# A change to a kernel

A Trainium2 kernel in Tile. Each change is traced through the code before it is run; then its result is given, and at the end why.

## The inputs

From the reference program:

~~~python
kernel_name = 'mk_sandwich_d1_jaxref_r4_25b501'
~~~

The reference program's inputs, by name, type and shape:

~~~text
L0_attn_hidden_states: float32 [16, 512, 256]
L0_attn_Wq: float32 [256, 256]
L0_attn_bq: float32 [256]
L0_attn_Wk: float32 [256, 256]
L0_attn_bk: float32 [256]
L0_attn_Wv: float32 [256, 256]
L0_attn_bv: float32 [256]
L0_ffn_ln_gamma: float32 [256]
L0_ffn_ln_beta: float32 [256]
L0_ffn_abel_w: float32 [256, 256]
L0_ffn_abel_b: float32 [256]
L0_ffn_moe_gate_w: float32 [256, 8]
L0_ffn_moe_gate_b: float32 [8]
L0_ffn_ew1: float32 [8, 256, 512]
L0_ffn_eb1: float32 [8, 512]
L0_ffn_ew2: float32 [8, 512, 256]
L0_ffn_eb2: float32 [8, 256]
L0_ffn_gens: float32 [3, 256, 256]
L0_ffn_gc_w: float32 [512, 1]
L0_ffn_gc_b: float32 [1]
~~~

## The kernel

This version passes the check below. Parts that the changes do not touch are left out, as marked.

~~~python
import math
from contextlib import ExitStack
import concourse.bass as bass
import concourse.tile as tile
from concourse import bass_isa, mybir
from concourse._compat import with_exitstack
from concourse.masks import make_identity
F32 = mybir.dt.float32
I32 = mybir.dt.int32
BF16 = mybir.dt.bfloat16
AF = mybir.ActivationFunctionType
ALU = mybir.AluOpType
AX = mybir.AxisListType
PSUM = bass.MemoryType.PSUM
P = 128
B, S, D = 16, 512, 256
H, HD, BLK = 16, 16, 64
NG = H // 4
E, HID = 8, 512
G = 256
PAGES = 2 * B * S // G + E - 1
ROW = D + 3
NOWHERE = 1 << 20
W = D + 1
NROT = 3
EPS = 1e-5
TAYLOR = 15
HALVINGS = 2
MOST_NORM = 8.0
MOST_HALVINGS = 100
BIG = 2.0**96
FAR = 2.0**80
ORDER = [1, 2, 0, 7, 3, 4, 5, 6]
MEET = [[(0, 320)], [(0, 512)], [(64, 448)], [(128, 256), (320, 512)]]
MET = [sum(hi - lo for lo, hi in runs) for runs in MEET]
PACKS = [
# ... lines 37 to 40 left out
BESIDE = ["pcpcc", "rpcceed", "ppcPpd", "rcpd", "cpcd", "cpPddd", "Pccrdd", "PccPcdd"]
BESIDE_BEFORE_LAST = [*BESIDE[:-1], "cccddc"]
BESIDE_LAST = ["eedcccc", "rcddc", "rc", "cccd", "ccccdddd", "rddcdd", "cr", ""]
LAST = "cllllrclrclrlrwwwwwwlllcwwllllcclwwwwllwlllcccccc" + 19 * "w" + 8 * "l"
EARLY_TURNS = 31
MOST = 68
KNOWN = 32
RUNS = [(0, 0, 1, 2), (1, 0, 0, 1), (1, 64, 7, 1), (2, 0, 3, 2), (3, 0, 5, 2)]
@with_exitstack
def kernel_body(ctx: ExitStack, tc: tile.TileContext, a: dict, out: bass.AP):
    nc = tc.nc
    x = a["x"]
    ENG = mybir.EngineType
    keep = ctx.enter_context(tc.tile_pool(name="keep", bufs=1))
    ident = keep.tile([P, P], F32, name="ident")
    make_identity(nc, ident)
    halves = keep.tile([P, 2, 4], F32, name="halves")
# ... lines 58 to 60 left out
    rot = keep.tile([P, 2, W], F32, name="rot")
    left = keep.tile([P, 1], I32, name="left")
    opened = keep.tile([P, 1], I32, name="opened")
    small_rows = keep.tile([P, NROT, 3, 2], F32, name="small_rows")
    sums = keep.tile([P, B * 4, H], F32, name="sums")
    spread = keep.tile([P, B, 2, 4], F32, name="spread")
    power = keep.tile([P, B, 2, 4], F32, name="power")
    above = keep.tile([P, B, 4], F32, name="above")
    whose = [
        keep.tile([1, n], I32, name=f"whose{i}")
        for i, n in enumerate((KNOWN, MOST - KNOWN, PAGES - MOST))
    ]
    gamma, beta = (keep.tile([P, 2], F32, name=n) for n in ("gamma", "beta"))
    gcw = [keep.tile([P, D], F32, name=f"gcw{i}") for i in range(2)]
    gcb = keep.tile([P, 1], F32, name="gcb")
    def constants():
        nc.sync.dma_start(gamma, a["gamma"])
        nc.sync.dma_start(beta, a["beta"])
        for i in range(2):
            nc.sync.dma_start(gcw[i], a["gcw"][i * D : (i + 1) * D].partition_broadcast(P))
        nc.sync.dma_start(gcb, a["gcb"].partition_broadcast(P))
    dram = ctx.enter_context(tc.tile_pool(name="dram", bufs=1, space=bass.MemoryType.DRAM))
    slots_d = dram.tile([PAGES * G, ROW], F32, name="slots_d")
    made_d = dram.tile([2 * B * S, W], F32, name="made_d")
    x1_d = dram.tile([B, P, 4, D], F32, name="x1_d")
    lin_d = dram.tile([B, P, 4, D], F32, name="lin_d")
    eb2r_d = dram.tile([E, W], F32, name="eb2r_d")
    stored = {}
    def scattered(key, inst, behind=None):
        tc.declare_no_dep(inst.ins, group=key, reason="no row is stored twice, or once it is read")
        tc.add_to_no_dep_group(key, inst.ins)
        stored.setdefault(key, []).append(inst.ins.name)
        if behind is not None:
            waits(inst, behind)
    def waits(inst, name):
        tc.add_manual_dep(
            inst.ins,
            name,
            mybir.DependencyInfo(mybir.DependencyClass.Sync, mybir.DependencyReason.DATA),
            reason="reads or overwrites what that stored",
        )
    def gathered(key, inst, until=None):
        for name in stored[key][:until]:
            waits(inst, name)
        tc.add_to_no_dep_group(key, inst.ins)
    def asked(slots, i):
        lo, hi = ((0, KNOWN), (KNOWN, MOST), (MOST, PAGES))[i]
        first = slots_d.bitcast(I32).rearrange("(n g) c -> n g c", g=G)[lo:hi, 0, D + 2]
        gathered(slots, nc.sync.dma_start(whose[i], first.unsqueeze(0)))
    def place(b, t, store=False, part=slice(0, 4)):
        for c, p0, blk, n in RUNS:
            if not part.start <= c < part.stop:
                continue
            here = t[p0 : p0 + n * BLK, c, :]
            there = (out if store else x)[b, blk * BLK : (blk + n) * BLK, :]
            nc.sync.dma_start(*((there, here) if store else (here, there)))
    def generators(rp):
        ga = rp.tile([P, NROT, 2, D], F32, name="ga")
        nc.sync.dma_start(ga, a["gens"].rearrange("g (k p) c -> p g k c", p=P))
        gt = rp.tile([P, NROT, 2, D], F32, name="gt")
        nc.sync.dma_start(gt, a["gens_t"].rearrange("g (k p) c -> p g k c", p=P))
        eb2t = rp.tile([P, 2, E], F32, name="eb2t")
        nc.sync.dma_start(eb2t, a["eb2_t"].rearrange("(k p) e -> p k e", p=P))
        return ga, gt, eb2t
    def unit(rp):
        eye = rp.tile([P, 2, D], F32, name="eye")
        nc.gpsimd.memset(eye, 0.0)
        for k in range(2):
            nc.gpsimd.tensor_copy(eye[:, k, k * P : (k + 1) * P], ident)
        return eye
    def halvings(rp, ga):
        rows = rp.tile([P, NROT, 2], F32, name="rowsums")
        nc.vector.tensor_reduce(rows, ga, AX.X, ALU.add, apply_absolute_value=True)
        rowmax = rp.tile([P, NROT], F32, name="rowmax")
        nc.vector.tensor_reduce(rowmax, rows, AX.X, ALU.max)
        norm = rp.tile([P, NROT], F32, name="norm")
        nc.gpsimd.partition_all_reduce(norm, rowmax, P, bass_isa.ReduceOp.max)
        expo = rp.tile([P, NROT], I32, name="expo")
# ... lines 139 to 141 left out
        more = rp.tile([P, NROT], I32, name="more")
# ... lines 143 to 145 left out
    def product(ps, lhs_t, rhs):
        for m in range(2):
            for k in range(2):
                nc.tensor.matmul(
                    ps[:, m, :],
                    lhs_t[:, k, m * P : (m + 1) * P],
                    rhs[:, k, :],
                    start=k == 0,
                    stop=k == 1,
                )
    def turned(rps, tag, x):
        ps = rps.tile([P, 2, D], F32, tag=tag, name="flip")
        for k in range(2):
            for m in range(2):
                nc.tensor.transpose(
                    ps[:, m, k * P : (k + 1) * P], x[:, k, m * P : (m + 1) * P], ident
                )
        return ps
    def rotated(rp, rps, tag, eb2t, ps, copy=nc.vector.tensor_copy):
        copy(rot[:, :, 0:D], ps)
        for k in range(2):
            junk = rp.tile([P, D], F32, name="junk")
# ... lines 168 to 171 left out
        ps = rps.tile([E, W], F32, tag=tag, name="eb2ps")
        for k in range(2):
            nc.tensor.matmul(ps, eb2t[:, k, :], rot[:, k, :], start=k == 0, stop=k == 1)
        eb2r = rp.tile([E, W], F32, name="eb2r")
        nc.vector.tensor_copy(eb2r, ps)
        nc.sync.dma_start(eb2r_d, eb2r)
    def rotations(rp, rps, tag, got, late):
        ga, gt, eb2t = got
        a2, a3, a3t, y = (rp.tile([P, 2, D], F32, name=n) for n in ("a2", "a3", "a3t", "y"))
        coef = [1.0 / math.factorial(n) for n in range(TAYLOR + 1)]
        def copy(dst, ps):
            (nc.scalar.copy if late else nc.vector.tensor_copy)(dst, ps)
        def multiplied(lhs_t, rhs):
            ps = rps.tile([P, 2, D], F32, tag=tag, name="power")
            product(ps, lhs_t, rhs)
            return ps
        def third(dst, n, x):
            nc.vector.tensor_scalar(dst, x, coef[n + 1], None, ALU.mult)
            nc.vector.scalar_tensor_tensor(dst, a2, coef[n + 2], dst, ALU.mult, ALU.add)
            for k in range(2):
                own = dst[:, k, k * P : (k + 1) * P]
                nc.vector.scalar_tensor_tensor(own, ident, coef[n], own, ALU.mult, ALU.add)
        def tested(g, i, x, most):
            rows = small_rows[:, g, i, :]
            nc.vector.tensor_reduce(rows, x, AX.X, ALU.add, apply_absolute_value=True)
            nc.vector.tensor_scalar(rows, rows, most, None, ALU.is_le)
# ... lines 198 to 242 left out
    def any_rotations():
        with tc.tile_pool(name="rots", bufs=1) as rp, tc.tile_pool(
            name="rotps", bufs=2, space=PSUM
        ) as rps:
# ... lines 247 to 249 left out
            expo = rp.tile([P, NROT], I32, name="scale_e")
            nc.vector.tensor_scalar(expo, more, -1.0, 127.0 - HALVINGS, ALU.mult, ALU.add)
            scale = rp.tile([P, NROT], I32, name="scale")
            nc.vector.tensor_scalar(scale, expo, 23, None, ALU.logical_shift_left)
            scale = scale.bitcast(F32)
            xx = rp.tile([P, NROT, 2, D], F32, name="xx")
            xt = rp.tile([P, NROT, 2, D], F32, name="xt")
# ... lines 257 to 262 left out
            for n in range(TAYLOR - 1, 0, -1):
                for g in range(NROT):
                    ps = rps.tile([P, 2, D], F32, tag="a", name="horner")
# ... lines 266 to 271 left out
            def square(g):
                ps = rps.tile([P, 2, D], F32, tag="a", name="sq")
                product(ps, xt[:, g], xx[:, g])
                ps_t = rps.tile([P, 2, D], F32, tag="b", name="sq_t")
                product(ps_t, xx[:, g], xt[:, g])
                nc.vector.tensor_copy(xx[:, g], ps)
                nc.scalar.copy(xt[:, g], ps_t)
# ... lines 279 to 285 left out
            ps = rps.tile([P, 2, D], F32, tag="a", name="r12")
            product(ps, xt[:, 1], xx[:, 2])
            nc.vector.tensor_copy(xx[:, 1], ps)
            ps = rps.tile([P, 2, D], F32, tag="a", name="r012")
# ... lines 290 to 292 left out
    def norms(pool, src, n):
        mv = pool.tile([P, 4, 2], F32, tag="mv", name="mv")
        for c in range(n):
            moments(pool, mv, src(c), c)
        return mv, deviations(pool, mv, n)
    def moments(pool, mv, src, c):
        st = pool.tile([P, 6], F32, tag="st", name="st")
        nc.vector.bn_stats(st, src)
        nc.vector.bn_aggr(mv[:, c, :], st)
    def deviations(pool, mv, n):
        rs = pool.tile([P, 4], F32, tag="rs", name="rs")
        nc.vector.tensor_scalar(rs[:, :n], mv[:, :n, 1], EPS, None, ALU.add)
        nc.gpsimd.tensor_tensor(rs[:, :n], rs[:, :n], neghalf[:, :n], ALU.pow)
        return rs
    def normed(dst, src, mv, rs, c):
        nc.vector.tensor_scalar(
            dst, src, mv[:, c, 0:1], rs[:, c : c + 1], ALU.subtract, ALU.mult
        )
    def flipped(pool, src, k):
        ps = pool.tile([P, 4, P], F32, tag="m", name="flip")
        for c in range(4):
            nc.tensor.transpose(ps[:, c, :], src[:, c, k * P : (k + 1) * P], ident)
        return ps.rearrange("p c t -> p (c t)")
    def met(c):
        at = 0
        for lo, hi in MEET[c]:
            yield slice(lo, hi), slice(at, at + hi - lo)
            at += hi - lo
    def attention(lowered, slots, ffn):
        att = ctx.enter_context(ExitStack())
        one = att.enter_context(tc.tile_pool(name="one", bufs=1))
        small = att.enter_context(tc.tile_pool(name="small", bufs=6))
        xp = att.enter_context(tc.tile_pool(name="xp", bufs=4))
        rt = att.enter_context(tc.tile_pool(name="route", bufs=1))
        ps_m = att.enter_context(tc.tile_pool(name="ps_m", bufs=3, space=PSUM))
        early = ctx.enter_context(ExitStack())
        right = {"side": "right"}
        first = early.enter_context(tc.tile_pool(name="first", bufs=1, **right))
        qk = early.enter_context(tc.tile_pool(name="qk", bufs=6, **right))
        pp = early.enter_context(tc.tile_pool(name="probs", bufs=8, **right))
        ps_s = early.enter_context(tc.tile_pool(name="ps_s", bufs=2, space=PSUM, **right))
        ps_o = early.enter_context(tc.tile_pool(name="ps_o", bufs=1, space=PSUM, **right))
        added = [first.tile([P, NG, S], F32, name=f"added_{n}") for n in "qk"]
        def weight(name, cols):
            t = first.tile([P, 2, cols], F32, name=name)
            nc.scalar.dma_start(t, a[name].rearrange("(k p) c -> p k c", p=P))
            return t
        def const(name, shape, src, queue=nc.scalar):
            t = one.tile(shape, F32, name=name)
            queue.dma_start(t, src)
            return t
        xs = {}
        def load(b):
            xs[b] = xp.tile([P, 4, D], F32, name="x")
            place(b, xs[b])
# ... lines 348 to 356 left out
        for name in ("row_q", "row_k"):
            row[name] = pp.tile([P, 2, S], F32, tag="p", name=name)
# ... lines 359 to 361 left out
        warm = one.tile([P, 1], F32, name="warm")
# ... lines 363 to 373 left out
        for i in range(2):
            v = first.tile([P, 4, H, 32], F32, name=f"vals{i}")
            vals.append(v)
        def blank(v):
            nc.gpsimd.memset(v, 0.0)
            nc.gpsimd.memset(v[:, :, :, HD : HD + 1], 1.0)
        def add_rows():
            for t, name, bias in zip(added, ("row_q", "row_k"), (bq, bk)):
                for g in range(NG):
                    own = bias[:, g : g + 1]
                    less = (own, ALU.add, ALU.subtract)
                    if name == "row_q" or lowered:
                        less = (None, ALU.add)
                    nc.vector.tensor_scalar(t[:, g, :], row[name][:, g % 2, :], own, *less)
        tops = []
        for i in range(4 if lowered else 0):
            t = one.tile([P, 4, P], F32, name=f"tops{i}")
# ... lines 391 to 393 left out
        def project(b):
            mv = small.tile([P, 4, 2], F32, tag="mv", name="mv")
# ... lines 396 to 401 left out
            h = one.tile([P, 4, D], F32, name="h")
# ... lines 403 to 405 left out
            ht = one.tile([P, 2, S], F32, name="ht")
# ... lines 407 to 409 left out
            hk = one.tile([P, 2, S], F32, name="hk")
            def queries_or_keys(u, i):
                kept, w, src = ((qs, wq, ht), (ks, wk, hk))[i]
                ps = ps_m.tile([P, S], F32, tag="m", name="proj")
# ... lines 414 to 421 left out
                for odd in range(2):
                    g = 2 * u + odd
                    t = qk.tile([P, S], F32, tag="qk"[i], name="qk")
# ... lines 425 to 428 left out
            def values(c):
                ps = ps_m.tile([P, D], F32, tag="m", name="projv")
# ... lines 431 to 462 left out
        def largest(b, g):
            q, k = qs[b, g], ks[b, g]
            top = tops[(b * NG + g) % 4]
            for c in range(4):
                for two_heads in range(2):
                    ps = ps_s.tile([P, 2, S], F32, tag="s", name="score")
# ... lines 469 to 483 left out
        def scores(b, g, pack):
            q, k = qs[b, g], ks[b, g]
            ps = [ps_s.tile([P, 2, S], F32, tag="s", name="score") for _ in range(2)]
# ... lines 487 to 496 left out
            for i in range(2):
                pr = pp.tile([P, 2, S], F32, tag="p", name="prob")
# ... lines 499 to 501 left out
        def weigh(b, g, pack, got):
            first, last = pack is PACKS[0], pack is PACKS[-1]
            if first:
                pos[0] = ps_o.tile([P, S], F32, tag="o", name="att")
# ... lines 506 to 515 left out
            if last:
                if g == 0:
                    outs[b] = one.tile([P, NG, S], F32, tag="outs", name="outs", bufs=2)
                nc.scalar.copy(outs[b][:, g, :], po)
        pos = {}
        def close(b):
            o = outs.pop(b)
            ctxs = one.tile([P, 4, D], F32, tag="passing", name="ctxs")
            mv = small.tile([P, 4, 2], F32, tag="mv", name="mv")
            for c in range(4):
                ps = ps_m.tile([P, H, 32], F32, tag="m", name="back")
# ... lines 527 to 532 left out
                rec = (
                    small.tile([P, H], F32, name="rec") if lowered else sums[:, 4 * b + c, :]
# ... lines 535 to 547 left out
            mv1 = small.tile([P, 4, 2], F32, tag="mv", name="mv")
# ... lines 549 to 571 left out
            rows = one.tile([P, 2, 4, ROW], F32, name="rows", bufs=2)
# ... lines 573 to 577 left out
            xn = one.tile([P, 2, S], F32, tag="passing", name="xn")
# ... lines 579 to 587 left out
            lin = one.tile([P, 4, D + E], F32, name="lin")
            for c in range(4):
                ps = ps_m.tile([P, D + E], F32, tag="m", name="abel")
# ... lines 591 to 617 left out
        before = one.tile([P, 2, P], BF16, name="before")
# ... lines 619 to 622 left out
        number = one.tile([P, 2, 4, E], F32, name="number")
# ... lines 624 to 629 left out
        empty = one.tile([P, ROW], F32, name="empty")
        nc.gpsimd.memset(empty, 0.0)
        nc.gpsimd.memset(empty.bitcast(I32)[:, D : D + 1], NOWHERE)
        count = one.tile([P, 5, E], F32, name="count")
        nc.vector.memset(count[:, 4, :], 0.0)
        filled = one.tile([P, E], F32, name="filled")
        nc.vector.memset(filled, 0.0)
        behind = one.tile([P, E], F32, name="behind")
        nc.vector.memset(behind, 0.0)
        def route(b, lg, rows):
            big = [P, 4, E, E]
            over = rt.tile(big, F32, name="over")
            ties = rt.tile(big, F32, name="ties")
# ... lines 643 to 657 left out
            rank = rt.tile([P, 4, E], F32, name="rank")
            nc.vector.tensor_reduce(rank, over, AX.X, ALU.add)
            chosen = rt.tile([P, 2, 4, E], F32, name="chosen")
            for r in range(2):
                nc.vector.tensor_scalar(chosen[:, r], rank, float(r), None, ALU.is_equal)
            either = rt.tile([P, 4, E], BF16, name="either")
            nc.vector.tensor_scalar(either, rank, 2.0, None, ALU.is_lt)
            which = rt.tile([P, 2, 4, E], F32, name="which")
# ... lines 666 to 671 left out
            first = rt.tile([P, 4], F32, name="top")
            nc.vector.tensor_reduce(first, lg, AX.X, ALU.max)
            work = rt.tile([P, 2, 4, E], F32, name="work")
            nc.vector.tensor_tensor(work[:, 0], chosen[:, 1], lg, ALU.mult)
            apart = rt.tile([P, 4], F32, name="apart")
# ... lines 677 to 683 left out
            whom = rt.tile([P, 2, 4], F32, name="whom")
# ... lines 685 to 694 left out
            ps = ps_m.tile([P, 2, 4, E], F32, tag="m", name="places")
# ... lines 696 to 709 left out
            place_ = rt.tile([P, 4, E], F32, name="place_")
            nc.vector.tensor_tensor(place_, ps[:, 0], count[:, 0:4, :], ALU.add)
            whole = rt.tile([P, E], I32, name="whole")
# ... lines 713 to 716 left out
            now = rt.tile([P, E], F32, name="now")
            nc.vector.tensor_copy(now, whole)
            used = rt.tile([P, 1], F32, name="used")
            nc.vector.tensor_reduce(used, filled, AX.X, ALU.add)
            more = rt.tile([P, E], F32, name="more")
            nc.vector.tensor_tensor(more, now, filled, ALU.subtract)
            earlier = rt.tile([P, E, E], F32, name="earlier")
# ... lines 724 to 727 left out
            ahead = rt.tile([P, E], F32, name="ahead")
# ... lines 729 to 732 left out
            step = rt.tile([P, E], F32, name="step")
# ... lines 734 to 736 left out
            edge = rt.tile([P, E], F32, name="edge")
            nc.vector.tensor_scalar(edge, filled, float(G), None, ALU.mult)
            wide = [P, 4, E]
            further = rt.tile(wide, F32, name="further")
# ... lines 741 to 746 left out
            nc.vector.tensor_tensor(
                place_, place_, behind.unsqueeze(1).to_broadcast(wide), ALU.add
            )
            nc.vector.tensor_tensor(place_, place_, further, ALU.add)
            both = [P, 2, 4, E]
            nc.vector.tensor_tensor(
                work, chosen, place_.unsqueeze(1).to_broadcast(both), ALU.mult
            )
            slot = rt.tile([P, 2, 4], F32, name="slot")
            nc.vector.tensor_reduce(slot, work, AX.X, ALU.add)
            slot_i = rt.tile([P, 2, 4], I32, name="slot_i")
# ... lines 758 to 772 left out
        for _ in range(3):
            next(ahead)
        add_rows()
        for _ in range(5):
            next(ahead)
        emptied = nc.sync.dma_start(
            slots_d.rearrange("(n p) c -> p n c", p=P),
            empty.unsqueeze(1).to_broadcast([P, PAGES * G // P, ROW]),
        ).ins.name
        if not lowered:
            nc.vector.tensor_scalar(gcb, gcb, 0.5, None, ALU.mult)
        packs = [(b, g, pack) for b in range(B) for g in range(NG) for pack in PACKS]
        ready = {}
        def prepare(n):
            if n < len(packs):
                b, g, pack = packs[n]
                if lowered and pack is PACKS[0]:
                    largest(b, g)
                ready[n] = scores(b, g, pack)
        none = iter(())
        beside = {"p": none, "P": project(1), "c": none, "d": none, "e": none, "r": turns}
        beside["p"] = ahead
        for n, pieces in enumerate(("ppppP", "pP", "pPPP")):
            prepare(n)
            for which in pieces:
                next(beside[which])
        for b in range(B):
            for rest in (beside["p"], beside["e"]):
                assert next(rest, None) is None
            beside["p"] = beside["P"]
            beside["P"] = project(b + 2) if b + 2 < B else none
            beside["e"] = beside["d"]
            beside["d"] = beside["c"]
            beside["c"] = close(b - 1) if b > 0 else none
            if 0 < b and b + 2 < B:
                load(b + 2)
            pieces = BESIDE
            if b + 2 >= B:
                pieces = BESIDE_LAST if b + 1 == B else BESIDE_BEFORE_LAST
            for g in range(NG):
                now = 3 * (b * NG + g)
                prepare(now + 3)
                for n in range(now, now + 3):
                    weigh(*packs[n], ready.pop(n))
                for half in range(2):
                    prepare(now + 4 + half)
                    for which in pieces[2 * g + half]:
                        if which == "r" and b + 1 < B:
                            if taken == EARLY_TURNS:
                                continue
                            taken += 1
                        next(beside[which], None)
                if b == KNOWN * G // (2 * S) + 2 and g == 0:
                    asked(slots, 0)
        for which in ("p", "d", "e"):
            assert next(beside[which], None) is None
        early.close()
        ready, beside["w"] = second_weights(ffn)
        beside["l"] = close(B - 1)
        late.append(True)
        for which in LAST:
            next(beside[which], None)
        for which in ("c", "l", "w", "r"):
            assert next(beside[which], None) is None
        in_order.close()
        att.close()
        return ready
    def second_weights(ffn):
        right = {"side": "right"}
        four = ffn.enter_context(tc.tile_pool(name="wfour", bufs=4, **right))
        one = ffn.enter_context(tc.tile_pool(name="wone", bufs=1, **right))
        ps_e = ffn.enter_context(tc.tile_pool(name="pw_e", bufs=4, space=PSUM, **right))
        w2t = {}
        def load(e):
            w2t[e] = four.tile([P, 2, HID], F32, tag="w2t", name="w2t")
            nc.sync.dma_start(w2t[e], a["ew2_t"][e].rearrange("(k p) c -> p k c", p=P))
        for e in range(4):
            load(e)
        w2 = one.tile([P, E, HID // P, W], F32, name="w2")
        eb2r = one.tile([P, E, W], F32, name="eb2r_b")
        def multiplied():
            for e in range(E):
                for m in range(HID // P):
                    ps = ps_e.tile([P, W], F32, tag="e", name="w2r")
# ... lines 857 to 870 left out
    def experts(slots, results, judged, ffn, ready):
        four, ps_e, w2, eb2r = ready
        one = ffn.enter_context(tc.tile_pool(name="wtests", bufs=1))
        two = ffn.enter_context(tc.tile_pool(name="wtwo", bufs=2))
        three = ffn.enter_context(tc.tile_pool(name="wthree", bufs=3))
        small = ffn.enter_context(tc.tile_pool(name="wsmall", bufs=8))
        ps_h = ffn.enter_context(tc.tile_pool(name="pw_h", bufs=2, space=PSUM))
        ps_t = ffn.enter_context(tc.tile_pool(name="pw_t", bufs=2, space=PSUM))
        def fetch(n):
            i = sum(n >= first for first in (KNOWN, MOST))
            at = n - (0, KNOWN, MOST)[i]
            e = nc.values_load(
                whose[i][0:1, at : at + 1],
                engines=[ENG.SP, ENG.PE, ENG.DVE],
                min_val=0,
                max_val=E - 1,
                skip_runtime_bounds_check_because="each is below E, or 0",
            )
            w1 = four.tile([P, 2 * HID + HID // P], F32, name="w1")
            nc.sync.dma_start(w1, a["w1"][bass.ds(e, 1)].rearrange("e p c -> p (e c)"))
            rows = two.tile([P, 2, ROW], F32, name="rows", bufs=7)
            gathered(
                slots,
                nc.sync.dma_start(
                    rows, slots_d[n * G : (n + 1) * G, :].rearrange("(j p) c -> p j c", p=P)
                ),
            )
            return e, w1, rows
        def flip(rows):
            ps = ps_t.tile([P, 2, 2, P], F32, name="flip")
            xn = two.tile([P, 2, G], F32, name="xn")
            for k in range(2):
                for j in range(2):
                    nc.tensor.transpose(
                        ps[:, k, j, :], rows[:, j, k * P : (k + 1) * P], ident
                    )
            for k in range(2):
                nc.scalar.activation(
                    xn[:, k, :],
                    ps[:, k].rearrange("p j t -> p (j t)"),
                    AF.Identity,
                    bias=beta[:, k : k + 1],
                    scale=gamma[:, k : k + 1],
                )
            return xn
        def hidden(w1, xn, h, half):
            pair = ps_h.tile([P, 2, G], F32, name="hid_ps")
            for m in range(2 * half, 2 * half + 2):
                for k in range(2):
                    nc.tensor.matmul(
                        pair[:, m % 2, :],
                        w1[:, k * HID + m * P : k * HID + (m + 1) * P],
                        xn[:, k, :],
                        start=k == 0,
                        stop=k == 1,
                    )
            for m in range(2 * half, 2 * half + 2):
                nc.scalar.activation(
                    h[:, m, :],
                    pair[:, m % 2, :],
                    AF.Gelu,
                    bias=w1[:, 2 * HID + m : 2 * HID + m + 1],
                )
        def result(e, rows, h, made, j):
            ps = ps_e.tile([P, W], F32, tag="e", name="eo")
            for m in range(HID // P):
                nc.tensor.matmul(
                    ps,
                    h[:, m, j * P : (j + 1) * P],
                    w2[:, bass.ds(e, 1), m, :].rearrange("p e d -> p (e d)"),
                    start=m == 0,
                    stop=m == HID // P - 1,
                )
            nc.vector.tensor_tensor(
                made[:, j, :],
                ps,
                eb2r[:, bass.ds(e, 1), :].rearrange("p e d -> p (e d)"),
                ALU.add,
            )
            nc.vector.tensor_scalar(
                made[:, j, :], made[:, j, :], rows[:, j, D + 1 : D + 2], None, ALU.mult
            )
            scatter = nc.gpsimd.indirect_dma_start(
                made_d,
                bass.IndirectOffsetOnAxis(rows.bitcast(I32)[:, j, D : D + 1], 0),
                made[:, j, :],
                None,
                bounds_check=2 * B * S - 1,
                oob_is_err=False,
            )
            scattered(results, scatter)
        def leave(b, until, parts):
            x1 = three.tile([P, 4, D], F32, name="x1")
            nc.sync.dma_start(x1, x1_d[b])
            abel = three.tile([P, 4, D], F32, name="abel")
            nc.sync.dma_start(abel, lin_d[b])
            yield
            gate = small.tile([P, 4], F32, name="gate")
            for half in range(2):
                cs = range(2 * half, 2 * half + 2)
                own = abel[:, 2 * half : 2 * half + 2, :]
                nc.scalar.activation(own, own, AF.Gelu)
                yield
                for c in cs:
                    junk = two.tile([P, D], F32, name="junk")
                    nc.vector.tensor_tensor_reduce(
                        junk, abel[:, c, :], gcw[0], 1.0, 0.0, ALU.mult, ALU.add, gate[:, c : c + 1]
                    )
            moe = two.tile([P, 2, 4, W], F32, name="moe")
            for part in parts:
                for r in range(2):
                    taken = nc.sync.dma_start(
                        moe[:, r, part],
                        made_d.rearrange("(r b c p) d -> r b p c d", r=2, b=B, p=P)[r, b][:, part],
                    )
                    gathered(results, taken, until[b])
            yield
            yield
            y = moe[:, 0]
            g = small.tile([P, 2, 4], F32, name="g")
            xi = two.tile([P, 4, D], F32, name="xi")
            mv = small.tile([P, 4, 2], F32, tag="mv", name="mv")
            rs = small.tile([P, 4], F32, tag="rs", name="rs")
            off = small.tile([P, 4], F32, name="off")
            for part in parts:
                nc.vector.tensor_tensor(y[:, part], y[:, part], moe[:, 1, part], ALU.add)
                nc.vector.tensor_tensor(gate[:, part], gate[:, part], y[:, part, D], ALU.add)
            yield
            for part in parts:
                nc.scalar.activation(g[:, 0, part], gate[:, part], AF.Tanh, bias=gcb, scale=0.5)
            for part in parts:
                for i, sign in ((1, -0.5), (0, 0.5)):
                    nc.vector.tensor_scalar(
                        g[:, i, part], g[:, 0, part], sign, 0.5, ALU.mult, ALU.add
                    )
                n = part.stop - part.start
                nc.vector.tensor_tensor(
                    g[:, :, part],
                    g[:, :, part],
                    power[:, b, 1, part].unsqueeze(1).to_broadcast([P, 2, n]),
                    ALU.mult,
                )
                for c in range(part.start, part.stop):
                    for i, (t, to) in enumerate(((y, x1), (abel, xi))):
                        nc.vector.scalar_tensor_tensor(
                            xi[:, c, :],
                            t[:, c, 0:D],
                            g[:, i, c : c + 1],
                            to[:, c, :],
                            ALU.mult,
                            ALU.add,
                        )
                    moments(small, mv, xi[:, c, :], c)
                    if c in (0, 2):
                        yield
                nc.vector.scalar_tensor_tensor(
                    rs[:, part], spread[:, b, 1, part], EPS, mv[:, part, 1], ALU.mult, ALU.add
                )
                nc.gpsimd.tensor_tensor(rs[:, part], rs[:, part], neghalf[:, part], ALU.pow)
            yield
            for part in parts:
                nc.vector.scalar_tensor_tensor(
                    off[:, part], mv[:, part, 0], -1.0, rs[:, part], ALU.mult, ALU.mult
                )
                nc.vector.tensor_tensor(off[:, part], off[:, part], above[:, b, part], ALU.add)
                for c in range(part.start, part.stop):
                    nc.scalar.activation(
                        xi[:, c, :],
                        xi[:, c, :],
                        AF.Identity,
                        bias=off[:, c : c + 1],
                        scale=rs[:, c : c + 1],
                    )
                    if c == 1:
                        yield
            yield
            for part in parts:
                nc.vector.tensor_tensor(x1[:, part], x1[:, part], xi[:, part], ALU.add)
                place(b, x1, store=True, part=part)
            yield
        def sane(least, i):
            flat = sums.rearrange("p c h -> p (c h)")
            n = B * H
            flat = flat[:, i * n : (i + 1) * n]
            fine = two.tile([P, n], F32, name="fine")
            nc.vector.tensor_scalar(fine, flat, 1 / FAR, None, ALU.is_ge)
            nc.vector.scalar_tensor_tensor(fine, flat, FAR, fine, ALU.is_le, ALU.mult)
            nc.vector.tensor_reduce(least[:, i : i + 1], fine, AX.X, ALU.min)
        def judge(least):
            some = one.tile([P, 1], F32, name="some")
            nc.vector.tensor_reduce(some, least, AX.X, ALU.min)
            few = one.tile([P, 1], F32, name="few")
            nc.vector.tensor_reduce(few, small_rows.rearrange("p g i k -> p (g i k)"), AX.X, ALU.min)
            nc.vector.tensor_tensor(some, some, few, ALU.min)
            nc.vector.tensor_scalar(some, some, 0.5, None, ALU.is_lt)
            most = one.tile([P, 1], F32, name="most")
            nc.gpsimd.partition_all_reduce(most, some, P, bass_isa.ReduceOp.max)
            nc.vector.tensor_scalar(left, most, 0.5, None, ALU.is_gt)
        last = [min((b + 1) * 2 * S // G + E - 2, MOST - 1) for b in range(B)]
        early = 2
        whole, by_two = [slice(0, 4)], [slice(0, 2), slice(2, 4)]
        until = {}
        least = one.tile([P, 4], F32, name="least")
        in_order = {ENG.PE, ENG.DVE, ENG.Activation, ENG.Pool}
        more = nc.values_load(opened[0:1, 0:1], min_val=0, max_val=PAGES)
        with tc.If(more > MOST), tc.manual_schedule(engines=in_order):
            asked(slots, 2)
            for n in range(MOST, PAGES):
                e, w1, rows = fetch(n)
                xn = flip(rows)
                h = two.tile([P, HID // P, G], F32, name="hid")
                made = four.tile([P, 2, W], F32, name="made")
                for half in range(2):
                    hidden(w1, xn, h, half)
                for half in range(2):
                    result(e, rows, h, made, half)
        with tc.manual_schedule(engines=in_order):
            fetched = [fetch(n) for n in range(3)]
            xns = [flip(fetched[n][2]) for n in range(2)]
            h = two.tile([P, HID // P, G], F32, name="hid")
            for half in range(2):
                hidden(fetched[0][1], xns[0], h, half)
            leaving = []
            for n in range(MOST):
                if n + 3 < MOST:
                    fetched.append(fetch(n + 3))
                if n == KNOWN // 2:
                    asked(slots, 1)
                if n + early in last:
                    b = last.index(n + early)
                    leaving.append(leave(b, until, whole if b + 1 < B else by_two))
                if n + 2 < MOST:
                    xns.append(flip(fetched[n + 2][2]))
                e, _, rows = fetched[n]
                made = four.tile([P, 2, W], F32, name="made")
                later = two.tile([P, HID // P, G], F32, name="hid")
                for half in range(2):
                    if n + 1 < MOST:
                        hidden(fetched[n + 1][1], xns[n + 1], later, half)
                    result(e, rows, h, made, half)
                    if half == 0:
                        for batch in leaving:
                            next(batch, None)
                        for b in {MOST - 1: (B - 3, B - 2)}.get(n, (B - 3,) * (n + 4 >= MOST)):
                            next(leaving[b])
                h = later
                if n in last:
                    until[last.index(n)] = len(stored[results])
                if judged and n < 4:
                    sane(least, n)
                elif judged and n == 4:
                    judge(least)
            next(leaving[-1])
            for batch in leaving:
                for _ in batch:
                    pass
    def layer(lowered, slots, results):
        with ExitStack() as ffn:
            ready = attention(lowered, slots, ffn)
            experts(slots, results, not lowered, ffn, ready)
# ... lines 1131 to 1135 left out
def _laid_out(i):
# ... lines 1137 to 1139 left out
    def paired(w):
        w = w.reshape(*w.shape[:-1], NG // 2, 2, 4, HD)
        return np.swapaxes(w, -3, -2).reshape(*w.shape[:-4], D)
    def apart(b):
        wide = np.zeros((NG // 2, 2, 4, 2, HD), t)
        for odd in range(2):
            wide[:, odd, :, odd] = b.reshape(NG // 2, 2, 4, HD)[:, odd]
        return wide.reshape(NG, P).T
# ... lines 1148 to 1150 left out
    for odd in range(2):
        owns[:, odd, :, odd] = 1.0
        row_k[:, 1 - odd, 0, odd] = -1.0
        for n in range(8):
            meets = {0, 7, n} | ({n - 1, n + 1} & set(range(8)))
            met = np.isin(block, list(range(8) if n in (0, 7) else meets))
            row_q[:, 1 - odd, 1 + n, odd] = block == n
            row_k[:, 1 - odd, 1 + n, odd] = np.where(met, 0.0, -BIG)
    lower = np.broadcast_to(np.tril(np.ones((E, E), t), -1).reshape(-1), (P, 4, E * E))
    def cols(v):
        return v.reshape(-1, P).T
    got = {
# ... lines 1163 to 1187 left out
        "gcw": f["L0_ffn_gc_w"].reshape(-1),
        "gcb": f["L0_ffn_gc_b"],
        "lower": lower,
    }
    return {n: np.ascontiguousarray(v) for n, v in got.items()}
def kernel(**inputs):
# ... lines 1194 to 1197 left out
    for name, v in _laid_out(inputs).items():
        arrays[f"in_{name}"] = v
        args[name] = nc.dram_tensor(
            f"in_{name}", v.shape, mybir.dt.from_np(v.dtype), kind="ExternalInput"
        ).ap()
    out = nc.dram_tensor("out_x", (B, S, D), F32, kind="ExternalOutput").ap()
# ... lines 1204 to 1207 left out
~~~

## The check

Each version is built for the chip and then run in the instruction-level simulator with its race detector on. The run must end, and the outputs must be finite and agree with the reference within bounds. A version can fail by a data race, a semaphore race, a deadlock, NaN or inf, wrong values, a read of memory that it has not written, or a refusal by the build. The simulator fills memory that was never written with NaN and refuses most reads of bytes that still belong to an earlier tile. Tile gives a tile its slot at its first write; tiles of one tag take their slots in the order in which the code first writes them, while other ready work may be reordered; a deadlock over slots is found when the kernel is built. The race detector takes semaphore waits and drains, with what follows from them, as order. Queue order serves between TensorE's matmuls and transposes, except in the row-tile case below; on another engine it does not order a compute instruction's write after an earlier compute instruction's read, whatever the distance. It also counts as data races, when nothing orders them, two engines on one PSUM bank and 32-partition quadrant, reads included; two matmuls from different row tiles of one tiling mode into one bank and quadrant; and two Pool instructions in which different Q7 cores both read or both write the same 16 partitions, the cores being counted from each operand's start partition. A wait on an engine's compute instruction covers its earlier compute instructions. Most reads of SBUF or PSUM bytes last written under another tensor's name are refused, padding included.

## Change 1, to the kernel above

~~~diff
--- before.py
+++ after.py
@@ -959,23 +959,30 @@
                 oob_is_err=False,
             )
             scattered(results, scatter)
-        def leave(b, until, parts):
+        def leave(b, until):
             x1 = three.tile([P, 4, D], F32, name="x1")
             nc.sync.dma_start(x1, x1_d[b])
             abel = three.tile([P, 4, D], F32, name="abel")
             nc.sync.dma_start(abel, lin_d[b])
             yield
             gate = small.tile([P, 4], F32, name="gate")
+            xi = two.tile([P, 4, D], F32, name="xi")
+            back = power[:, b, 1]
             for half in range(2):
-                cs = range(2 * half, 2 * half + 2)
                 own = abel[:, 2 * half : 2 * half + 2, :]
                 nc.scalar.activation(own, own, AF.Gelu)
                 yield
-                for c in cs:
+                for c in range(2 * half, 2 * half + 2):
                     junk = two.tile([P, D], F32, name="junk")
                     nc.vector.tensor_tensor_reduce(
                         junk, abel[:, c, :], gcw[0], 1.0, 0.0, ALU.mult, ALU.add, gate[:, c : c + 1]
                     )
+                    nc.vector.scalar_tensor_tensor(
+                        xi[:, c, :], abel[:, c, :], back[:, c : c + 1], x1[:, c, :], ALU.mult, ALU.add
+                    )
+            yield
+            whole, by_two = [slice(0, 4)], [slice(0, 2), slice(2, 4)]
+            parts = whole if b + 1 < B else by_two
             moe = two.tile([P, 2, 4, W], F32, name="moe")
             for part in parts:
                 for r in range(2):
@@ -987,67 +994,89 @@
             yield
             yield
             y = moe[:, 0]
-            g = small.tile([P, 2, 4], F32, name="g")
-            xi = two.tile([P, 4, D], F32, name="xi")
+            g = small.tile([P, 4], F32, name="g")
             mv = small.tile([P, 4, 2], F32, tag="mv", name="mv")
             rs = small.tile([P, 4], F32, tag="rs", name="rs")
             off = small.tile([P, 4], F32, name="off")
-            for part in parts:
+            def gates(part):
                 nc.vector.tensor_tensor(y[:, part], y[:, part], moe[:, 1, part], ALU.add)
                 nc.vector.tensor_tensor(gate[:, part], gate[:, part], y[:, part, D], ALU.add)
-            yield
-            for part in parts:
-                nc.scalar.activation(g[:, 0, part], gate[:, part], AF.Tanh, bias=gcb, scale=0.5)
-            for part in parts:
-                for i, sign in ((1, -0.5), (0, 0.5)):
-                    nc.vector.tensor_scalar(
-                        g[:, i, part], g[:, 0, part], sign, 0.5, ALU.mult, ALU.add
-                    )
-                n = part.stop - part.start
+                nc.scalar.activation(g[:, part], gate[:, part], AF.Tanh, bias=gcb, scale=0.5)
+            def other(part):
                 nc.vector.tensor_tensor(
-                    g[:, :, part],
-                    g[:, :, part],
-                    power[:, b, 1, part].unsqueeze(1).to_broadcast([P, 2, n]),
-                    ALU.mult,
-                )
-                for c in range(part.start, part.stop):
-                    for i, (t, to) in enumerate(((y, x1), (abel, xi))):
-                        nc.vector.scalar_tensor_tensor(
-                            xi[:, c, :],
-                            t[:, c, 0:D],
-                            g[:, i, c : c + 1],
-                            to[:, c, :],
-                            ALU.mult,
-                            ALU.add,
-                        )
-                    moments(small, mv, xi[:, c, :], c)
-                    if c in (0, 2):
-                        yield
+                    y[:, part, 0:D], y[:, part, 0:D], abel[:, part], ALU.subtract
+                )
+                nc.vector.tensor_scalar(g[:, part], g[:, part], 0.5, 0.5, ALU.mult, ALU.add)
+                nc.vector.tensor_tensor(g[:, part], g[:, part], back[:, part], ALU.mult)
+            def mixed(c):
+                nc.vector.scalar_tensor_tensor(
+                    xi[:, c, :], y[:, c, 0:D], g[:, c : c + 1], xi[:, c, :], ALU.mult, ALU.add
+                )
+                moments(small, mv, xi[:, c, :], c)
+            def scales(part):
                 nc.vector.scalar_tensor_tensor(
                     rs[:, part], spread[:, b, 1, part], EPS, mv[:, part, 1], ALU.mult, ALU.add
                 )
                 nc.gpsimd.tensor_tensor(rs[:, part], rs[:, part], neghalf[:, part], ALU.pow)
-            yield
-            for part in parts:
+            def shifts(part):
                 nc.vector.scalar_tensor_tensor(
                     off[:, part], mv[:, part, 0], -1.0, rs[:, part], ALU.mult, ALU.mult
                 )
                 nc.vector.tensor_tensor(off[:, part], off[:, part], above[:, b, part], ALU.add)
-                for c in range(part.start, part.stop):
-                    nc.scalar.activation(
-                        xi[:, c, :],
-                        xi[:, c, :],
-                        AF.Identity,
-                        bias=off[:, c : c + 1],
-                        scale=rs[:, c : c + 1],
-                    )
-                    if c == 1:
-                        yield
-            yield
-            for part in parts:
+            def normed_mix(c):
+                nc.scalar.activation(
+                    xi[:, c, :],
+                    xi[:, c, :],
+                    AF.Identity,
+                    bias=off[:, c : c + 1],
+                    scale=rs[:, c : c + 1],
+                )
+            def stored_sum(part):
                 nc.vector.tensor_tensor(x1[:, part], x1[:, part], xi[:, part], ALU.add)
                 place(b, x1, store=True, part=part)
-            yield
+            if b + 1 < B:
+                part = parts[0]
+                gates(part)
+                yield
+                other(part)
+                mixed(0)
+                yield
+                mixed(1)
+                mixed(2)
+                yield
+                mixed(3)
+                scales(part)
+                yield
+                shifts(part)
+                normed_mix(0)
+                normed_mix(1)
+                yield
+                normed_mix(2)
+                normed_mix(3)
+                yield
+                stored_sum(part)
+                yield
+            else:
+                first, second = parts
+                gates(first)
+                other(first)
+                mixed(0)
+                mixed(1)
+                scales(first)
+                gates(second)
+                other(second)
+                shifts(first)
+                normed_mix(0)
+                normed_mix(1)
+                mixed(2)
+                mixed(3)
+                scales(second)
+                stored_sum(first)
+                shifts(second)
+                normed_mix(2)
+                normed_mix(3)
+                stored_sum(second)
+                yield
         def sane(least, i):
             flat = sums.rearrange("p c h -> p (c h)")
             n = B * H
@@ -1067,8 +1096,9 @@
             nc.gpsimd.partition_all_reduce(most, some, P, bass_isa.ReduceOp.max)
             nc.vector.tensor_scalar(left, most, 0.5, None, ALU.is_gt)
         last = [min((b + 1) * 2 * S // G + E - 2, MOST - 1) for b in range(B)]
-        early = 2
-        whole, by_two = [slice(0, 4)], [slice(0, 2), slice(2, 4)]
+        paces = [{k: 1 for k in range(-3, 2)}, {}]
+        paces[0].update({2: 3, 3: 2, 4: 2})
+        paces[1].update({4: 1})
         until = {}
         least = one.tile([P, 4], F32, name="least")
         in_order = {ENG.PE, ENG.DVE, ENG.Activation, ENG.Pool}
@@ -1090,15 +1120,19 @@
             h = two.tile([P, HID // P, G], F32, name="hid")
             for half in range(2):
                 hidden(fetched[0][1], xns[0], h, half)
-            leaving = []
+            leaving = {}
+            def go_on(n, half):
+                for b in leaving:
+                    for _ in range(paces[half].get(n - last[b], 0)):
+                        next(leaving[b])
             for n in range(MOST):
                 if n + 3 < MOST:
                     fetched.append(fetch(n + 3))
                 if n == KNOWN // 2:
                     asked(slots, 1)
-                if n + early in last:
-                    b = last.index(n + early)
-                    leaving.append(leave(b, until, whole if b + 1 < B else by_two))
+                if n + 3 in last:
+                    b = last.index(n + 3)
+                    leaving[b] = leave(b, until)
                 if n + 2 < MOST:
                     xns.append(flip(fetched[n + 2][2]))
                 e, _, rows = fetched[n]
@@ -1108,11 +1142,8 @@
                     if n + 1 < MOST:
                         hidden(fetched[n + 1][1], xns[n + 1], later, half)
                     result(e, rows, h, made, half)
-                    if half == 0:
-                        for batch in leaving:
-                            next(batch, None)
-                        for b in {MOST - 1: (B - 3, B - 2)}.get(n, (B - 3,) * (n + 4 >= MOST)):
-                            next(leaving[b])
+                    if n + 1 < MOST:
+                        go_on(n, half)
                 h = later
                 if n in last:
                     until[last.index(n)] = len(stored[results])
@@ -1120,9 +1151,10 @@
                     sane(least, n)
                 elif judged and n == 4:
                     judge(least)
-            next(leaving[-1])
-            for batch in leaving:
-                for _ in batch:
+            go_on(MOST - 1, 0)
+            next(leaving[B - 1])
+            for b in range(B):
+                for _ in leaving[b]:
                     pass
     def layer(lowered, slots, results):
         with ExitStack() as ffn:
~~~

### Trace

1. The hunks, in order.
 - `leave(b, until, parts)` loses `parts`. The `xi` tile (`two`, `bufs=2`, [P, 4, D]) is created near the start, `back = power[:, b, 1]` is named, each half writes `xi` from `abel` and `x1`, and a `yield` is added. `parts` is now computed inside.
 - The mix is rewritten as helpers (`gates`, `other`, `mixed`, `scales`, `shifts`, `normed_mix`, `stored_sum`). `g` shrinks to [P, 4], and `y` is overwritten with `y - abel`.
 - The tail has a 13-yield path for `b + 1 < B` and an unbroken path for the last batch.
 - `early` is replaced by `paces`, `leaving` becomes a dict, `go_on(n, half)` steps the batches, and a batch is created at `n + 3 in last`.
 - The end of the loop calls `go_on(MOST - 1, 0)`, then `next(leaving[B - 1])`, then drains every batch in order.

2. Is the algebra kept? The old code formed `x1 + y*g0 + abel*g1` with g0 = (0.5t + 0.5)·back and g1 = (0.5 − 0.5t)·back. Since g0 + g1 = back, the new form `abel*back + x1`, then `(y - abel)*g0 + xi`, is the same value. Column D of `y` is read by `gates` before `other`, and `other` touches only `0:D`. The values agree.

3. Are the new operands legal? `back[:, c : c + 1]` is a [P, 1] slice of an fp32 SBUF tile. `abel`, `x1`, `y` and `xi` are SBUF fp32 starting at partition 0, so the two tensor inputs share a quadrant. No PSUM operand is added.

4. Who writes what the new early instruction reads? `abel` comes from the `lin_d` DMA and the Gelu over `own`. Columns 0 and 1 are written by half 0, and c runs over 0 and 1 there; half 1 does 2 and 3. `x1` comes from its DMA. These are tracked tile dependencies, and Tile sets the semaphores for them. `xi` is fully written before `mixed` reads it.

5. Values of `last`: `min(4*(b+1) + 6, 67)`. So b=0 gives 10, b=1 gives 14, b=12 gives 58, b=13 gives 62, b=14 gives 66, and b=15 gives 67 (70 is cut to 67). They are all distinct, so `last.index` is unambiguous, and n = 7 creates batch 0. Creation of b=13 is at 59, b=14 at 63, and b=15 at 64.

6. Count the yields of an ordinary batch: loads (1), half 0 (2), half 1 (3), the added one (4), after the gathers (5), the bare one (6), `gates` (7), `other`/`mixed(0)` (8), `mixed(1)`, `mixed(2)` (9), `mixed(3)`/`scales` (10), `shifts` and two `normed_mix` (11), two `normed_mix` (12), `stored_sum` (13).
 `paces` gives 1 each at offsets −3 to 1 (5 in all), 3 at offset 2 (8), 2 at offset 3 (10), 2 at offset 4 half 0 (12), and 1 at offset 4 half 1 (13). A bare `next` therefore never meets StopIteration on that path.

7. Is `until[b]` set before use? The gathers run in `next` number 5, at n = last + 1. `until` is set at the end of n = last. For b=14 that is `go_on(67, 0)` after the loop, with `until[14]` set at n=66. For b=15, calls 1 to 4 fall at n = 64, 65, 66 and the final `go_on`. Call 5 is `next(leaving[B - 1])`, and `until[15]` was set at n=67. There is no KeyError.

8. Slots of `x1` and `abel` (three each). First write is at offset −3 and last use at offset 4 for `x1`, at offset 2 for `abel`. At n=64 batches 13, 14 and 15 are live, and batch 12 ended at n=62. Three slots suffice.
 `moe` has two slots, written from offset 1. Batch 13 stops using its `moe` after `mixed(3)`, at n=65; 14 and 15 follow after the loop. That fits.

9. Slots of `xi` (two). The first write is now in `next` number 3, after yield 2, when half 0 runs its `scalar_tensor_tensor`. The last use is the `tensor_tensor(x1, x1, xi)` in `stored_sum`, in `next` number 13.
 In the steady state batch b holds a slot from last − 1 to last + 4, half 1. Batch b+1 takes one at last + 3, and b+2 at last + 7. Two live at most. For example b=0 holds n = 9..14, b=1 holds 13..18, and b=2 starts at 17.

10. The tail breaks the spacing, because `last[15]` is only one after `last[14]`. By hand:
 - b=13: write at n=61; at n=66 offset 4, half 0 makes calls 11 and 12 (`normed_mix`), and half 1 makes call 13 (`stored_sum`).
 - b=14: call 3 is at n=65 (offset −1), so it takes the second slot, freed by b=12 at n=62.
 - b=15: call 1 at n=64, call 2 at n=65, call 3 at n=66, offset −1, half 0.
 So in `go_on(66, 0)` batch 15 issues its first `xi` write on the Vector engine, while batches 13 and 14 both hold slots. Batch 13's last reader comes only in `go_on(66, 1)`.

11. Can something move that reader ahead? Both instructions are `nc.vector` work inside `with tc.manual_schedule(engines=in_order)`, and `in_order` contains `ENG.DVE`. The Vector order is the written order: batch 15's `xi` write, then among later work batch 13's `stored_sum`. A tile's slot is released only after all its accessors. The write needs slot 13, slot 13 needs `stored_sum`, and `stored_sum` stands behind the write. The second slot is no way out, since batch 14's `xi` is read only in the final drain. This is a cycle on one engine.

12. Is there a third slot anywhere? The call is `two.tile([P, 4, D], F32, name="xi")` with no `bufs` override, and `two` is `wtwo` with `bufs=2`. The only other `xi` line was removed. In the old version `xi` was first written after the gathers, so batch 15's write came after batch 13 had been stepped to its end.

13. Other places, briefly. `junk` is used and freed within neighbouring Vector instructions. `gate`, `g`, `rs`, `off` and `mv` have eight slots for at most three live batches. In the last batch `stored_sum(first)` precedes `shifts(second)`, over disjoint columns. None of these fails.

14. Forecast. The `xi` slot cycle at n=66 follows from fixed constants and does not depend on data or timing. It is met when slots are assigned at build, ahead of any run-time fault. What is not confirmed is the precise behaviour of `manual_schedule`, which is inferred from its name and the `in_order` set. A deadlock found by the build is expected.

Verdict before the run: it deadlocks (chance of passing: 5 in 100).

### Result

The version deadlocked.

~~~text
DeadlockException: Deadlock detected!
Tile xi_13747 (needed by I-13799, InstTensorScalarPtr from kernel.py::980) is waiting for a slot of tag 'xi' (without tag= or offset=, a tile's tag is its name) of pool 'wtwo' (bufs=2); all of that tag's slots are held by xi_13400, xi_13675.
If the tiles on a line above must be live at the same time, raise bufs= for their tag or give some of them another tag.
  line 1236, in kernel: with tile.TileContext(nc) as tc:
~~~

## Trying a fix

Step 10 already found this fault: `xi_13747` is batch 15's, refused at line 980, and the holders `xi_13400` and `xi_13675` are those of batches 13 and 14 in `wtwo` with `bufs=2`. A repair must write batch 13's `stored_sum` first; moving offset -1 to half 1 needs no third slot.

~~~diff
--- before.py
+++ after.py
@@ -1097,7 +1097,7 @@
             nc.vector.tensor_scalar(left, most, 0.5, None, ALU.is_gt)
         last = [min((b + 1) * 2 * S // G + E - 2, MOST - 1) for b in range(B)]
-        paces = [{k: 1 for k in range(-3, 2)}, {}]
+        paces = [{k: 1 for k in (-3, -2, 0, 1)}, {}]
         paces[0].update({2: 3, 3: 2, 4: 2})
-        paces[1].update({4: 1})
+        paces[1].update({-1: 1, 4: 1})
         until = {}
         least = one.tile([P, 4], F32, name="least")
~~~

In `go_on(66, 1)` the dict yields batch 13 before batch 15, so `stored_sum` precedes the third `xi` write on the Vector engine. Each ordinary batch still makes 13 calls, and batch 15 still makes its fourth in `go_on(67, 0)`. The gathers stay at offset 1, after `until` is set, and no space is added. What remains is a race or second slot cycle that the build stopped short of; none is visible in the printed lines. Chance of passing: 90 in 100.

The patched version passed the check.

The run confirms that the build finds no slot cycle and that the simulated outputs pass; the patched version was not run on a chip. The patch cures the fault. It gives up the third call's place in half 0, for every batch, though only batch 15 needed the move. The try's "must write batch 13's `stored_sum` first" is too strong, since a third slot would break this cycle too.

## Why change 1 failed

A tile of a full tag needs a holder's release, and on an engine kept in written order that release cannot wait behind the new tile's first write. The rule comes from slots being given at first write and from `manual_schedule(engines=in_order)`, which contains `ENG.DVE`. The order of the calls comes from the code. Before the change, `xi` was first written in a batch's seventh call. Batch 15 reached that call only in the final drain, after batch 13 had been stepped to its end.

On a chip. The build stops while the instructions are being ordered, so no program exists and nothing reaches a chip.

The trace in hindsight. The forecast was right. Steps 10 and 11 decided it. Recounted, 10, 62, 66, 67 and the 13 yields hold, and so does step 12's claim about the old version: batch 13's twelfth and last yield came at n=67. One slip changes nothing: step 1 gives the tail 13 yields, but that is the count of the whole generator, as step 6 has it, and the tail alone has seven. Step 14 admitted a guess about `manual_schedule`; the results fit it: the slot wait was not resolved by reordering, and the patched version, which changes only the order of the calls, passes.

To carry over. When a change moves a pool tile's first write earlier in interleaved generators under a manual schedule, count the live tiles of that tag against `bufs` at the irregular end of the loop, where batches come closer together, and check that, where all slots are held, at least one holder's last accessor is written before the new first write.
